# A change to a kernel

A Trainium2 kernel in raw Bass. Each change is traced through the code before it is run; then its result is given, and at the end why.

## The inputs

From the reference program:

~~~python
kernel_name = 'mk_adaln_attn_ffn_d2_seqx_r8_929da6'
~~~

The reference program's inputs, by name, type and shape:

~~~text
x: float32 [4, 256, 256]
fside_BxSxS_0: float32 [4, 256, 256]
cond_512: float32 [4, 64]
L0_cond_w: float32 [256]
L0_cond_u: float32 [256]
L0_attn_w_qkv: float32 [256, 768]
L0_attn_w_o: float32 [256, 256]
L0_attn_dw1: float32 [256, 1, 4, 128]
L0_attn_qkw: float32 [1, 4, 128, 4, 16]
L0_attn_dd_w: float32 [256, 1, 64]
L0_cond2_w: float32 [256]
L0_cond2_u: float32 [256]
L0_ffn_router_w: float32 [16, 256]
L0_ffn_w_gate: float32 [16, 256, 176]
L0_ffn_w_up: float32 [16, 256, 176]
L0_ffn_w_down: float32 [16, 176, 256]
L0_ffn_sh_gate: float32 [256, 704]
L0_ffn_sh_up: float32 [256, 704]
L0_ffn_sh_down: float32 [704, 256]
L0_ffn_sh_gate_w: float32 [256, 1]
L1_cond_w: float32 [256]
L1_cond_u: float32 [256]
L1_attn_wq: float32 [256, 256]
L1_attn_wk: float32 [256, 64]
L1_attn_wv: float32 [256, 64]
L1_attn_wo: float32 [256, 256]
L1_cond2_w: float32 [256]
L1_cond2_u: float32 [256]
L1_ffn_W1: float32 [8, 256, 512]
L1_ffn_b1: float32 [8, 512]
L1_ffn_W2: float32 [8, 512, 512]
L1_ffn_b2: float32 [8, 512]
L1_ffn_W3: float32 [8, 512, 256]
L1_ffn_b3: float32 [8, 256]
L1_ffn_Wg: float32 [256, 8]
L1_ffn_bg: float32 [8]
~~~

## The kernel

This version passes the check below. Parts that the changes do not touch are left out, as marked.

~~~python
from contextlib import ExitStack
import concourse.bass as bass
from concourse import mybir
import numpy as np
F32 = mybir.dt.float32
BF16 = mybir.dt.bfloat16
F16 = mybir.dt.float16
U32 = mybir.dt.uint32
ALU = mybir.AluOpType
ACT = mybir.ActivationFunctionType
X = mybir.AxisListType.X
P = 128
# ... lines 13 to 15 left out
TT = T // P
BANK = 512
N0, HD0 = 16, 16
# ... lines 19 to 75 left out
    def tell(self, ins, sem, value):
        ins.then_inc(sem, 1)
        self.last = (sem, value)
    def settle(self):
        self.eng.wait_ge(*self.last)
def spread(ap, axis, n):
    shape = list(ap.shape)
    return ap.unsqueeze(axis).broadcast_to(shape[:axis] + [n] + shape[axis:])
def build(nc, d, out, slots0, made0, slots, split1, made1):
    ctx = ExitStack()
    with ctx:
# ... lines 87 to 110 left out
        arena = sb("arena", ARENA)
# ... lines 112 to 128 left out
        dd, mixw, sq, ms = cut(TT, 64), cut(TT, 4, 4, N0), cut(TT * 4, 2, N0), cut(TT * 4, 2)
# ... lines 130 to 203 left out
        before, begin = cut1(2, E1 + 1), cut1(2, E1 + 1)
# ... lines 205 to 222 left out
        dve_own, act_own, pool_own = sem("dve_own"), sem("act_own"), sem("pool_own")
# ... lines 224 to 228 left out
        mix_ready, norm_in, norm_out = sem("mix_ready"), sem("norm_in"), sem("norm_out")
# ... lines 230 to 299 left out
        def _(sp):
# ... lines 301 to 321 left out
            for e in range(E1 + 2):
                sp.dma_start(slots[e * REGION:(e + 1) * REGION].rearrange("(a r) c -> r a c", r=P),
                             spread(d["blank"], 1, REGION // P)).then_inc(slots_blank, 16)
            for e in range(E0 + 1):
                sp.dma_start(slots0[e * REGION:(e + 1) * REGION].rearrange("(a r) c -> r a c", r=P),
                             spread(d["blank0"], 1, REGION // P)).then_inc(blank0, 16)
# ... lines 328 to 444 left out
        def _(pool):
# ... lines 446 to 461 left out
            for b in range(B):
                pool.wait_ge(norm_in, b + 1)
                pool.tensor_tensor(ms, ms, spread(small[:, 40:42], 1, TT * 4), ALU.pow).then_inc(norm_out, 1)
# ... lines 465 to 511 left out
        def _(act):
# ... lines 513 to 542 left out
            for b in range(B):
# ... lines 544 to 566 left out
                act.wait_ge(mix_ready, b + 1)
# ... lines 568 to 813 left out
        def _(dve):
# ... lines 815 to 827 left out
            cs(dve.tensor_tensor(dec[:], spread(small[:, 24:32], 2, B), spread(small[:, 8:12], 1, 4 * CT), ALU.mult))
# ... lines 829 to 891 left out
                    st(dve.scalar_tensor_tensor(
                        fac[:, bass.ds(i, 1), :, cols].rearrange("p i c t -> p (i c) t"), num[:],
                        oscale[:, bass.ds(b, 1)], den[:], ALU.mult, ALU.mult))
                    st.settle()
                def finish_first(c):
                    if c == 0:
                        dve.wait_ge(sums_out, nth + 1)
                    dve.wait_ge(*done["invert"])
                    st(dve.scalar_tensor_tensor(fac[:, 0, c, cols], num[:, c], oscale[:, 0:1], den[:, c],
                                                ALU.mult, ALU.mult))
                    st.settle()
                    if c == 0:
                        dve.wait_ge(sig_ready, 1)
                    ins = dve.scalar_tensor_tensor(xc[:, c], sig[:, c], 1.0, fac[:, 0, c, cols], ALU.add, ALU.mult)
                    if c == 0:
                        cs(ins)
                    else:
                        st.tell(ins, xc_ready, 1)
                if first:
                    return [lambda: forward(num, ekv), lambda: backward(backn, ekv), own_term, lambda: forward(den, ek),
                            lambda: backward(backd, ek), first_sums, floor, lambda: invert(0), lambda: invert(1),
                            lambda: finish_first(0), lambda: invert(2), lambda: invert(3), lambda: finish_first(1)]
                return [*([] if early else [shifted]), lambda: forward(num, ekv), lambda: forward(den, ek),
                        lambda: backward(backn, ekv), lambda: backward(backd, ek),
                        *([early_own_term, early_sums] if early else [own_term]), floor, *(lambda q=q: invert(q) for q in range(4)), finish]
            for step in slice_steps(0, 0, first=True):
                step()
            def condition_batch(b, which, count):
                dve.wait_ge(sig_ready, count)
                st.tell(dve.scalar_tensor_tensor(xc[:], sig[:], 1.0, fac[:, which, :, bass.ds(b * T, T)], ALU.add, ALU.mult),
                        xc_ready, count)
            dve.wait_ge(ld["x"], 48)
            cs(dve.tensor_scalar(ek[:, :, T:], kT[:, :, T:], 30.0, None, ALU.min))
            dve.wait_ge(c_act, 4)
            st(dve.tensor_tensor(ekv[:, :, T:], ek[:, :, T:], kT[:, :, T:], ALU.mult))
            split = []
            def residual_first(b):
                dve.wait_ge(tail_pe, b * TAIL0 + 6)
                here = xT[:, :, b * T:(b + 1) * T]
                st.tell(dve.tensor_tensor(here, here, ps[:, 4].rearrange("p (m t) -> p m t", m=CT), ALU.add),
                        x_done, b + 1)
            def condition_rows(which, cols, act_done, done):
                dve.wait_ge(route_act, act_done)
                st.tell(dve.scalar_tensor_tensor(hT[:, :, cols], hT[:, :, cols], 1.0, fac[:, which, :, cols], ALU.add, ALU.mult),
                        h_ready, done)
            own_terms = [(i, c, cols) for i, cols in ((2, slice(T, NT)), (3, slice(0, NT))) for c in range(CT)]
            def own_term_bounded(n):
                i, c, cols = own_terms[n]
                return dve.tensor_scalar(fac[:, i, c, cols], kT[:, c, cols], wu[:, 1, i, c:c + 1], 30.0, ALU.add, ALU.min)
            st(dve.memset(vs[:, :, :, 1], 0.0))
            for b in range(B):
                def scaled_qk(tt, event):
                    dve.wait_ge(projected, b * PROJ0 + 3 + 3 * tt)
                    st(dve.tensor_scalar(qk[:, tt, 0], ps[:, qk_bank(tt), 0:C], HD0 ** -0.5, None, ALU.mult))
                    st.tell(dve.tensor_copy(qk[:, tt, 1], ps[:, qk_bank(tt), C:]), evac_d, b * EVD0 + event)
                def heads(ap):
                    return ap.rearrange("p (n h) -> p n h", h=HD0)
                def stack_heads(tt):
                    q, k = heads(qk[:, tt, 0]), heads(qk[:, tt, 1])
                    dve.wait_ge(evac_a, b * EVA0 + 4 + 3 * tt)
                    st(dve.scalar_tensor_tensor(qs[:, tt, :, 0], spread(dd[:, tt, 0:16], 2, HD0), 1.0, q,
                                                ALU.add, ALU.mult))
                    st.tell(dve.tensor_tensor(ks[:, tt, :, 1], k, spread(dd[:, tt, 16:32], 2, HD0), ALU.mult),
                            stacked, b * 4 + tt + 1)
                scaled_qk(0, 1)
                st.settle()
                stack_heads(0)
                dve.wait_ge(projected, b * PROJ0 + 4)
                flat = mixw.rearrange("p t c i m -> p (t c) i m")
                st.tell(dve.tensor_copy(mixw.rearrange("p t c i m -> p (t c i m)"), ps[:, 6]), evac_d, b * EVD0 + 2)
                st.settle()
                st(dve.tensor_tensor(sq, flat[:, :, 0:2], flat[:, :, 0:2], ALU.mult))
                st.settle()
                st(dve.tensor_reduce(ms, sq, X, ALU.add))
                st.settle()
                st.tell(dve.tensor_scalar(ms, ms, 1.0 / N0, 1e-6, ALU.mult, ALU.add), norm_in, b + 1)
                for step in split[3:4]:
                    step()
                scaled_qk(1, 3)
                st.settle()
# ... lines 972 to 981 stand in the diff
                                         spread(mixw[:, tt, 0, 0:2], 3, HD0), ALU.mult))
# ... lines 983 to 988 stand in the diff
                for tt in range(TT):
                    ins = dve.tensor_copy(vs[:, tt, :, 0], heads(v0[:, tt]))
                    if tt:
# ... lines 992 to 997 stand in the diff
                st.tell(dve.tensor_copy(rankq[:, 0], ps[:, 2, 0:384]), evac_d, b * EVD0 + 6)
                st.settle()
                st(dve.tensor_tensor(fold, fold, fold_tmp, ALU.add))
                for step in split[4:6]:
                    step()
                st.settle()
                own_head = fold.rearrange("p t m n -> p t (m n)")[:, :, 0::N0 + 1]
                st(dve.tensor_tensor(own_head, own_head, dd[:, :, 48:64], ALU.add))
                def fold_values(n):
                    if n >= 4:
                        dve.wait_ge(pv_done, b * N0 + n - 3)
                    dve.tensor_tensor(folded[:, n % 4].rearrange("p t (n h) -> p t n h", h=HD0),
                                      v0.rearrange("p t (n h) -> p t n h", h=HD0), spread(fold[:, :, n], 3, HD0),
                                      ALU.mult).then_inc(folded_ready, 1)
                dve.wait_ge(projected, b * PROJ0 + 20)
                st.tell(dve.tensor_copy(rankkT[:, 0], ps[:, 4, 0:384]), evac_d, b * EVD0 + 7)
                st.settle()
                tiles = (slice(0, P), slice(P, 384))
                def first_rank(n):
                    s = n % 2
                    dve.wait_ge(s_ready, b * N0 + n + 1)
                    dve.wait_ge(second_ready, b * N0 + n + 1)
                    if n >= 2:
                        dve.wait_ge(p_exp, b * N0 + n - 1)
                    for tt in range(TT):
                        ins = dve.scalar_tensor_tensor(logit[:, s, tiles[tt]], rankq[:, 0, tiles[tt]],
                                                       mixw[:, tt, 0, 2, n:n + 1], ps[:, s, tiles[tt]],
                                                       ALU.mult, ALU.add)
                    st.tell(ins, s_read, b * N0 + n + 1)
                def maximum(n):
                    s = n % 2
                    for tt in range(TT):
                        ins = dve.tensor_tensor_reduce(logit[:, s, tiles[tt]], logit[:, s, tiles[tt]],
                                                       second[:, s, tiles[tt]], -1.0, 3.0e38, ALU.add, ALU.min,
                                                       nmax[:, s, tt:tt + 1])
                    st.tell(ins, lmax, b * N0 + n + 1)
                def mix(n):
                    dve.wait_ge(p_norm, b * N0 + n + 1)
                    if n % 2 or n == N0 - 2:
                        dve.wait_ge(h_done, b * N0 + n)
                    for i in range(2):
                        for tt in range(TT):
                            w = mixw[:, tt, 2, i, n:n + 1]
                            dst = mixq[:, i, tiles[tt]]
                            if n == 0:
                                ins = dve.tensor_scalar(dst, prob[:, n % 3, tiles[tt]], w, None, ALU.mult)
                            else:
                                ins = dve.scalar_tensor_tensor(dst, prob[:, n % 3, tiles[tt]], w, dst, ALU.mult, ALU.add)
                    st.tell(ins, h_done, b * N0 + n + 1)
                def invert(n):
                    dve.wait_ge(p_exp, b * N0 + n + 1)
                    st.tell(dve.reciprocal(rinv[:, n % 2], rsum[:, n % 2]), r_ready, b * N0 + n + 1)
                own, following = slice_steps(2 * b + 1, 2 * b + 1), slice_steps(2 * b + 2, 2 * b + 2)
                extra = {0: split[6:12] + own[0:1], 1: own[1:2], 2: own[2:3], 3: own[3:4], 4: own[4:5], 5: own[5:6],
                         7: own[6:9] + following[0:1]}
                for p in range(N0 // 2 + 1):
                    if p < N0 // 2:
                        first_rank(2 * p)
                        if p:
                            fold_values(2 * p)
                        dve.wait_ge(s_read, b * N0 + 2 * p + 1)
                        first_rank(2 * p + 1)
                        maximum(2 * p)
                        dve.wait_ge(s_read, b * N0 + 2 * p + 2)
                    if p == N0 // 2 and b == 0:
                        for step in own[9:12]:
                            step()
                        condition_batch(1, 0, 2)
                    if p:
                        mix(2 * p - 2)
                    else:
                        fold_values(0)
                    if p < N0 // 2:
                        maximum(2 * p + 1)
                        invert(2 * p)
                    if p:
                        mix(2 * p - 1)
                    else:
                        fold_values(1)
                    if p < N0 // 2:
# ... lines 1078 to 1093 left out
                for tt in range(TT):
                    turned_own = ps[:, 4 + tt].rearrange("p (n e h) -> p e n h", e=2, h=HD0)[:, 0]
                    st(dve.scalar_tensor_tensor(heads(o_tok[:, tt]), spread(dd[:, tt, 32:48], 2, HD0), 1.0, turned_own,
# ... lines 1097 to 1103 left out
                for i in range(2):
                    st(dve.tensor_tensor(o_tmp[:, i].rearrange("p t (n h) -> p t n h", h=HD0),
                                         ps[:, 2:4, i * C:(i + 1) * C].rearrange("p t (n h) -> p t n h", h=HD0),
                                         spread(mixw[:, :, 2, 2 + i], 3, HD0), ALU.mult))
# ... lines 1108 to 1120 left out
            def below_maximum(lg, pr, mx, told):
# ... lines 1122 to 1124 left out
                st.tell(dve.tensor_tensor(pr, lg[:, :, 0:n], spread(mx, 2, n), ALU.subtract), route_dve, told)
            def shares(pr, mx, act_done):
# ... lines 1127 to 1131 left out
                st(dve.tensor_tensor(pr, pr, spread(mx, 2, pr.shape[2]), ALU.mult))
# ... lines 1133 to 1162 left out
            st(dve.tensor_tensor(top0, top0, spread(mx0, 2, 8), ALU.mult))
# ... lines 1164 to 1167 left out
            for k in range(K0):
                st(dve.tensor_tensor(oh0[:, k], spread(iota[:], 1, TAU), spread(idf0[:, :, k], 2, E0), ALU.is_equal))
# ... lines 1170 to 1178 left out
            st(dve.tensor_tensor(place0, ranks, spread(iota_rows0[:, 0:E0], 1, TAU), ALU.add))
# ... lines 1180 to 1197 left out
            st(dve.tensor_tensor(begun0, spread(count, 2, TAU), spread(full_units0[:], 1, E0), ALU.is_ge))
# ... lines 1199 to 1219 left out
            for kind, which in kinds0:
                st(dve.tensor_tensor(passed0[:, which], spread(before0[:, kind], 1, which.stop - which.start),
                                     spread(iota_tiles0[:, which], 2, E0 + 1), ALU.is_le))
            st.settle()
            for kind, which in kinds0:
                st(dve.tensor_tensor(mine0[:, which], passed0[:, which], spread(begin0[:, kind], 1, which.stop - which.start),
# ... lines 1226 to 1283 left out
            def rotate(b):
# ... lines 1285 to 1290 left out
                c, s = spread(cosk, 2, 40), spread(sink, 2, 40)
# ... lines 1292 to 1333 left out
            def normalise(i):
# ... lines 1335 to 1340 left out
                for tt in range(TT):
# ... lines 1342 to 1344 left out
                    ins = dve.tensor_tensor(dst, o, spread(scale, 3, HD1), ALU.mult)
# ... lines 1346 to 1359 left out
            def logits1(part, bank, done, told):
                dve.wait_ge(route_pe, done)
                n = part.stop - part.start
                st(dve.tensor_tensor(lg1[:, part], ps[:, bank].rearrange("p (a n) -> p a n", n=64)[:, part, 0:E1],
                                     spread(bg1, 1, n), ALU.add))
                st.settle()
                below_maximum(lg1[:, part], pr1[:, part], mx1[:, part], told)
            def choose1(part):
                n = part.stop - part.start
                choose(pr1, top1, idf1, range(part.start, part.stop))
                for k in range(2):
                    st(dve.tensor_tensor(oh1[:, k, part], spread(iota1, 1, n), spread(idf1[:, part, k], 2, E1), ALU.is_equal))
# ... lines 1372 to 1382 left out
            def combine(part, told):
                n = part.stop - part.start
                for k in range(2):
                    st(dve.tensor_tensor(placed[:, k, part], oh1[:, k, part], spread(top1[:, part, k], 2, E1), ALU.mult))
# ... lines 1387 to 1397 left out
            def place_rows(part, done, told):
# ... lines 1399 to 1401 left out
                st(dve.tensor_tensor(place[:, part], ranks, spread(iota_rows[:, 0:E1], 1, n), ALU.add))
# ... lines 1403 to 1489 left out
            st(dve.tensor_tensor(begun, spread(count, 2, TAU), spread(full_units, 1, E1), ALU.is_ge))
# ... lines 1491 to 1508 left out
            for kind, which in kinds:
                n = which.stop - which.start
                st(dve.tensor_tensor(passed[:, which], spread(before[:, kind], 1, n), spread(iota_tiles[:, which], 2, E1 + 1),
                                     ALU.is_le))
            st.settle()
            for kind, which in kinds:
                st(dve.tensor_tensor(mine[:, which], passed[:, which], spread(begin[:, kind], 1, which.stop - which.start),
# ... lines 1516 to 1526 left out
            def pick(j):
# ... lines 1528 to 1532 left out
                st(dve.scalar_tensor_tensor(picked[:, 0:n], spread(rows[:, 0:n, C + 4], 2, 2), tile_e[:, t:t + 1],
# ... lines 1534 to 1559 left out
        def _(pe):
# ... lines 1561 to 1608 left out
            for b in range(B):
# ... lines 1610 to 1623 left out
                def scores(p):
# ... lines 1625 to 1632 left out
                    for n in pair:
                        mm(ps[:, n % 2, 0:384].rearrange("p (a j) -> p a j", a=3)[:, 0::2], identb[:],
                           spread(causal[:], 1, 2), False, False, True)
# ... lines 1636 to 1881 left out
            def scores(i, k):
# ... lines 1883 to 1893 left out
                for j in range(2):
                    o = ps[:, scores_bank(i, k) + j].rearrange("p (r s) -> p r s", r=nr)[:, :, n - P:n]
                    mm(o, identb[:], spread(causal[:], 1, nr), True, False, True)
# ... lines 1897 to 1913 left out
            def scoresT(i, k):
# ... lines 1915 to 1921 left out
                for j in range(2):
                    o = ps[:, 2 + j].rearrange("p (r t) -> p r t", r=nr)[:, :, 0:P]
                    mm(o, causal[:], spread(identb[:], 1, nr), True, False, True)
# ... lines 1925 to 2201 left out
~~~

## The check

Each version is built for the chip and then run in the instruction-level simulator with its race detector on. The run must end, and the outputs must be finite and agree with the reference within bounds. A version can fail by a data race, a semaphore race, a deadlock, NaN or inf, wrong values, a read of memory that it has not written, or a refusal by the build. The simulator fills memory that was never written with NaN and refuses most reads of bytes that still belong to an earlier tile.

## Change 1, to the kernel above

~~~diff
--- before.py
+++ after.py
@@ -972,10 +972,6 @@
                 stack_heads(1)
                 if b:
                     residual_first(b - 1)
-                dve.wait_ge(norm_out, b + 1)
-                st.tell(dve.tensor_tensor(flat[:, :, 0:2], flat[:, :, 0:2], spread(ms, 3, N0), ALU.mult),
-                        mix_ready, b + 1)
-                st.settle()
                 for tt in range(TT):
                     q, k = heads(qk[:, tt, 0]), heads(qk[:, tt, 1])
                     st(dve.tensor_tensor(qw[:, tt].rearrange("p i (n h) -> p i n h", h=HD0), spread(q, 1, 2),
@@ -983,6 +979,9 @@
                     st.tell(dve.tensor_tensor(kw[:, tt].rearrange("p i (n h) -> p i n h", h=HD0), spread(k, 1, 2),
                                               spread(mixw[:, tt, 1, 0:2], 3, HD0), ALU.mult),
                             stacked, b * 4 + tt + 3)
+                dve.wait_ge(norm_out, b + 1)
+                st.tell(dve.tensor_tensor(flat[:, :, 2:4], flat[:, :, 2:4], spread(ms, 3, N0), ALU.mult),
+                        mix_ready, b + 1)
                 for at, u in enumerate(TURNED_DVE):
                     dve.wait_ge(projected, b * PROJ0 + 8 + u)
                     st.tell(dve.tensor_copy(turned(u), turned_bank(u)), evac_d, b * EVD0 + 4 + at)
@@ -992,6 +991,7 @@
                         st.tell(ins, values_ready, b + 1)
                     else:
                         st(ins)
+                dve.wait_ge(mix_ready, b + 1)
                 for i, part in enumerate((fold, fold_tmp)):
                     st(dve.tensor_tensor(part, spread(mixw[:, :, 3, i], 3, N0), spread(mixw[:, :, 3, 2 + i], 2, N0), ALU.mult))
                 dve.wait_ge(projected, b * PROJ0 + 18)
~~~

### Trace

1. The hunks in order.
Hunk 1 removes, before the qw/kw loop, the wait on `norm_out`, the in-place scaling of `flat[:, :, 0:2]` by `ms` (which told `mix_ready`), and the settle.
Hunk 2 puts a wait on `norm_out` and a scaling of `flat[:, :, 2:4]`, telling `mix_ready`, after that loop.
Hunk 3 adds `dve.wait_ge(mix_ready, b + 1)` before the fold products.
Touched: `mixw` (TT,4,4,16), `ms` (TT*4,2), semaphores `norm_out` and `mix_ready`. No PSUM bank changes.

2. Shapes and engine rules. `flat[:, :, 2:4]` is [128, TT*4, 2, 16], and `spread(ms, 3, N0)` inserts axis 3 on [128, TT*4, 2], giving [128, TT*4, 2, 16]. The shapes match. Output and first input are the same elements at the same positions, as in the removed form, and everything is SBUF on DVE. The operand form is unchanged apart from the offset.

3. Is the algebra kept? For each group c, index i in {0,1} is the first factor and 2+i the second. `ms` for (t, c, i) formerly multiplied factor i; now it multiplies factor 2+i with the same i.
Group 3: fold uses `mixw[:, :, 3, i]` times `mixw[:, :, 3, 2 + i]`, so the product has ms once.
Group 2: `mix` uses `mixw[:, tt, 2, i, n]`, then `o_tmp` multiplies by `mixw[:, :, 2, 2 + i]`; ms once, and the path between is linear in the weight.
Group 0: `qw` uses `mixw[:, tt, 0, 0:2]`, and `first_rank` multiplies `rankq[:, 0]` by `mixw[:, tt, 0, 2, n]`; ms once.
Group 1: `kw` takes `mixw[:, tt, 1, 0:2]`; its second factor is applied in left-out lines. The same holds for rank 1 of group 0.

4. Is `ms` still computed from the raw first factor? `sq` is built from `flat[:, :, 0:2]` after the copy of ps[:, 6] is settled, reduced and settled, then turned to mean plus 1e-6 and told on `norm_in`. Pool's pow tells `norm_out`. Those lines stay, and 0:2 is never overwritten afterwards within the batch, so the statistic is right.

5. Do `qw` and `kw` read settled bytes without the removed settle? The Trainium skill says that DVE's per-op drain does not make a same-engine read-after-write safe, so each needs a wait or an explicit drain. `mixw` was copied, told on evac_d b*EVD0+2 and settled. `qk[:, 1]` was written by `scaled_qk(1, 3)`, followed by `st.settle()`; `qk[:, 0]` by `scaled_qk(0, 1)`, also settled. For b=0 that is everything the loop reads. For b>0, `residual_first` writes xT, which the loop does not read. No read depends on the removed settle.

6. The new write against the loop. `qw`/`kw` read i 0:2 and the scaling writes i 2:4, so the bytes are disjoint. Pool's write of `ms` is ordered by `dve.wait_ge(norm_out, b + 1)`, now directly before the read. For b=0 the wait is for 1; for the last batch, B.

7. Readers of 2:4 on DVE. The fold products read it after the new wait at b+1, and only the scaling increments `mix_ready`, once per batch in the printed code, so the count is b+1 exactly on completion. `first_rank` and `o_tmp` come later behind that same wait. The value copies between scaling and wait touch `vs` and `v0` only. In the `fold` loop nothing else needs the removed settle.

8. Could another engine read 2:4 too early? ACT has `act.wait_ge(mix_ready, b + 1)`, which now covers the 2:4 scaling. Before the change, 2:4 was final at evac_d b*EVD0+2, so a hidden reader could have used that event. Such a reader would be in left-out lines. The same omission hides whether ACT ever uses 0:2 alone.

9. Deadlock? Pool's pow waits on `norm_in`, told before the loop. Between the old and new place of the `mix_ready` tell stand only qw/kw instructions, with no wait. The `turned` waits on `projected` come after it, as before. The new self-wait in hunk 3 follows its increment in the same queue, so it is met.

10. Next batch reuse: batch 1's copy overwrites `mixw` after batch 0's DVE reads, and foreign readers sit behind whatever orders them today. The swap lengthens no printed DVE read beyond `o_tmp`, which read 2:4 already. Unnormalised intermediates change rounding only slightly, because the scale is relative.

11. Weighing: no printed fault. The riskiest new access is the in-place write of `flat[:, :, 2:4]`, closed on DVE by `dve.wait_ge(mix_ready, b + 1)` before fold and on ACT by its `mix_ready` wait. What remains is a hidden early reader of the second factors, a possible race. The forecast is a pass.

Verdict before the run: it passes the check (chance of passing: 76 in 100).

### Result

The version passed the check. It also gave the right result on a Trainium2 chip.

## Why change 1 passed

A near version failed with a data race:

~~~text
RaceCondition: Single-core race (core 0)
READ(arena) without proper synchronization with prior op WRITE(arena) which is DVE instruction #52, but this READ is only synchronized with DVE instructions through #51.
Prior Instruction I-5300 : DVE TensorTensor wait:S[norm_out]>=1 out=[dt.float32@arena_set+5152:[[31200, 128], [64, 8], [1, 32]]] in=[dt.float32@arena_set+5152:[[31200, 128], [64, 8], [1, 32]], dt.float32@arena_set+5888:[[31200, 128], [1, 16], [0, 16]]] op=AluOpType.mult  update:S[mix_ready]++1
[cut]
~~~

From that version to this one:

~~~diff
--- before.py
+++ after.py
@@ -992,4 +992,5 @@
                     else:
                         st(ins)
+                dve.wait_ge(mix_ready, b + 1)
                 for i, part in enumerate((fold, fold_tmp)):
                     st(dve.tensor_tensor(part, spread(mixw[:, :, 3, i], 3, N0), spread(mixw[:, :, 3, 2 + i], 2, N0), ALU.mult))
~~~

The change moves the factor `ms` from the first of each pair in `mixw` to the second. The easiest place to break was the DVE read right after the move. The fold products read `mixw[:, :, 3, 2 + i]`, which the new scaling of `flat[:, :, 2:4]` writes. The Trainium skill (VectorE, the DRAIN) says the drain does not make a same-engine read-after-write safe. The removed `st.settle()` stood between the old scaling of `0:2` and its readers, and `dve.wait_ge(mix_ready, b + 1)` now stands between the new scaling and the fold products.

The near version differs only by lacking that line. Its message names the write: a TensorTensor waiting `norm_out`>=1 and updating `mix_ready`. Its output starts at 5152. Counting back from `ms` at 5888, over 256 elements of `sq` and 512 of `mixw`, gives `mixw` at 5120, so 5152 is the start of 2:4. The reader was synchronised through #51, one short of write #52. The message cuts off the reader, which is likely the first fold product.

The qw/kw loop reads only `0:2`, so it needs neither the scaling nor its settle; its inputs were settled after `scaled_qk(1, 3)`. In each printed pair `ms` still enters once: folding, `qw` with `first_rank`, and rank weights into `o_tmp`.

The trace in hindsight. Step 7 decided it: it named the fold products as readers of 2:4 and closed them with the new wait at b+1. Step 5 rightly found no reader in the loop that needed the removed settle. Steps 3, 8 and 10 left doubts on unprinted lines: the second factors of group 1 and of rank 1 in group 0, an early reader on another engine, and reuse of `mixw` by the next batch. The pass shows no race or wrong value there in the simulator, and the chip run gave the right result in that run.

To carry over. When an in-place scaling moves to another slice and its settle is removed, list every later same-engine reader of the new slice and find a completion wait between the write and the first one; readers of the old slice may no longer need theirs.
